# A change to a kernel

A Trainium2 kernel in Tile for eight cores. Each change is traced through the code before it is run; then its result is given, and at the end why.

## The inputs

From the reference program:

~~~python
kernel_name = 'mk_decoder_postln_d1_seqx_r8_e45917'
~~~

The reference program's inputs, by name, type and shape, before any split over the cores:

~~~text
x: bfloat16 [4, 256, 128]
ctx_1024: bfloat16 [4, 512, 128]
L0_attn_Wq: bfloat16 [128, 128]
L0_attn_bq: bfloat16 [128]
L0_attn_Wk: bfloat16 [128, 128]
L0_attn_bk: bfloat16 [128]
L0_attn_Wv: bfloat16 [128, 128]
L0_attn_bv: bfloat16 [128]
L0_attn_Wo: bfloat16 [128, 128]
L0_attn_bo: bfloat16 [128]
L0_xattn_Wq: bfloat16 [128, 128]
L0_xattn_bq: bfloat16 [128]
L0_xattn_Wk: bfloat16 [128, 128]
L0_xattn_bk: bfloat16 [128]
L0_xattn_Wv: bfloat16 [128, 128]
L0_xattn_bv: bfloat16 [128]
L0_ffn_Wr: bfloat16 [8, 128]
L0_ffn_br: bfloat16 [8]
L0_ffn_W1: bfloat16 [8, 512, 128]
L0_ffn_b1: bfloat16 [8, 512]
L0_ffn_W2: bfloat16 [8, 128, 512]
L0_ffn_b2: bfloat16 [8, 128]
~~~

## The kernel

This version passes the check below.

~~~python
import numpy as np
import ml_dtypes
import concourse.bass as bass
from concourse import mybir
BF = mybir.dt.bfloat16
F32 = mybir.dt.float32
U32 = mybir.dt.uint32
ALU = mybir.AluOpType
ACT = mybir.ActivationFunctionType
ET = mybir.EngineType
G8 = [list(range(8))]
AX = mybir.AxisListType
EPS = 1e-5
def input_shard_spec():
    batch = ("core_a", "core_b")
    every = ("core_a", "core_b", "hbm")
    return {
        "x": (batch, None, None),
        "ctx_1024": (batch, None, None),
        "L0_ffn_W1": (every, None, None),
        "L0_ffn_W2": (every, None, None),
        "L0_ffn_b1": (every, None),
    }
ISQ = float(1.0 / np.sqrt(8.0))
REPS = float(np.sqrt(128.0 * EPS))
R128 = float(np.sqrt(128.0))
LIM_LO = 1e-25
LIM_HI = 1e25
def _tables():
    eye = np.eye(128)
    cen = eye - 1.0 / 128
    drop = eye.copy()
    drop[:, 0] -= 1.0
    drop[0, :] = 0.0
    eps = np.full((128, 2), EPS)
    eps[:, 0] = np.asarray(eps[:, 0], dtype=ml_dtypes.bfloat16).astype(np.float64)
    eps[:, 1] = EPS - eps[:, 0]
    tab_b = np.concatenate([cen, drop, eps, np.ones((128, 1)), np.full((128, 1), -1.0 / 128)], axis=1)
    io = np.broadcast_to(np.arange(8, dtype=np.float64)[None, :], (128, 8))
    row = np.arange(128)
    m = np.zeros((128, 2, 192))
    for p in range(2):
        for cc in range(2):
            key = 2 * (64 * cc + row % 64) + row // 64
            i = np.arange(128) if cc == 0 else np.arange(64, 128)
            delta = (2 * i + p)[None, :] - key[:, None]
            lg = np.where(delta > 0, -0.25 * np.log(np.maximum(delta, 1).astype(np.float64)), 0.0)
            m[:, p, 128 * cc : 128 * cc + len(i)] = np.where(delta < 0, -1e30, lg / ISQ)
    tab_a = np.concatenate([io, m.reshape(128, 384)], axis=1)
    return tab_a.astype(ml_dtypes.bfloat16), tab_b.astype(ml_dtypes.bfloat16)
def kernel(tc, ins, outs):
    nc = tc.nc
    out = outs[0]
    tab_a, tab_b = _tables()
    tab_a_d = nc.inline_tensor(tab_a, name="tab_a")
    tab_b_d = nc.inline_tensor(tab_b, name="tab_b")
    mm = nc.tensor.matmul
    tp = nc.tensor.transpose
    dve = nc.vector
    act = nc.scalar
    pool = nc.gpsimd
    with (
        tc.tile_pool(name="sb", bufs=1) as sb,
        tc.tile_pool(name="ps", bufs=1, space=bass.MemoryType.PSUM) as ps,
        tc.manual_schedule(engines={ET.PE, ET.Activation, ET.DVE, ET.SP, ET.Pool}),
    ):
        def S(shape, dt, name):
            return sb.tile(shape, dt, name=name, tag=name)
        def big(name, shape=(128, 512), dt=F32):
            return ps.tile(list(shape), dt, name=name, tag="big", bufs=4)
        def misc(name, shape, dt=F32):
            return ps.tile(list(shape), dt, name=name, tag="misc", bufs=3)
        dum = ps.tile([128, 512], F32, name="dum", tag="dum", bufs=1)
        x = S([128, 2, 128], BF, "x")
        ta = S([128, 392], BF, "ta")
        hm = S([128, 4], F32, "hm")
        w1n = S([128, 4], BF, "w1n")
        onet = S([128, 128], BF, "onet")
        epst = S([128, 128], BF, "epst")
        tb = S([128, 260], BF, "tb")
        wq = S([128, 128], BF, "wq")
        wk = S([128, 128], BF, "wk")
        wv = S([128, 128], BF, "wv")
        wo = S([128, 128], BF, "wo")
        w1 = S([128, 4, 128], BF, "w1")
        w2 = S([128, 128, 4], BF, "w2")
        ctx = S([128, 4, 128], BF, "ctx")
        wqx = S([128, 128], BF, "wqx")
        wkx = S([128, 128], BF, "wkx")
        wvx = S([128, 128], BF, "wvx")
        wrp = S([128, 128], BF, "wrp")
        b1 = S([128, 4], BF, "b1")
        bq = S([128, 1], BF, "bq")
        bv = S([128, 1], BF, "bv")
        bo = S([128, 1], BF, "bo")
        bqx = S([128, 1], BF, "bqx")
        bkx = S([128, 1], BF, "bkx")
        bvx = S([128, 1], BF, "bvx")
        b2p = S([128, 128], BF, "b2p")
        brp = S([1, 9], BF, "brp")
        ident_t = S([128, 128], BF, "ident_t")
        ident = ident_t[:]
        wrs = S([128, 9], BF, "wrs")
        dmk = S([128, 1], F32, "dmk")
        wz = S([128, 512], BF, "wz")
        va = S([128, 2, 16, 9], BF, "va")
        pc1 = S([128, 16, 128], BF, "pc1")
        ohp = S([128, 128], BF, "ohp")
        col = lambda k: ins[k].rearrange("(p o) -> p o", o=1)
        row = lambda k: ins[k].rearrange("(o d) -> o d", o=1)
        ld = nc.sync.dma_start
        pl = pool.dma_start
        act.preload_act_table_set("natural_log_exp_and_others")
        with nc.allow_non_contiguous_dma(reason="bias columns"):
            ld(out=x[:], in_=ins["x"][0].rearrange("(p c) d -> p c d", c=2))
            pt = nc.tensor.partition_id() % 2
            pl(out=bq[:], in_=col("L0_attn_bq"))
            pl(out=b1[:], in_=ins["L0_ffn_b1"][0].rearrange("(p c) -> p c", c=4))
            pool.memset(ident, 0.0)
            pool.affine_select(
                out=ident, in_=ident, compare_op=ALU.not_equal, fill=1.0, base=0,
                pattern=[[-1, 128]], channel_multiplier=1,
            )
            dve.memset(wz[:], 0.0)
            dve.memset(brp[:], 0.0)
            dve.memset(brp[0:1, 8:9], 1.0)
            dve.memset(wrp[:], 0.0)
            dve.memset(b2p[:], 0.0)
            dve.memset(ohp[:], 0.0)
            dve.memset(onet[:], 1.0)
            dve.memset(wrs[:], 0.0)
            dve.memset(dmk[:], 1.0)
            dve.memset(dmk[0:1, :], 0.0)
            dve.memset(epst[:], EPS)
            dve.memset(va[:], 1.0)
            pv = dve.partition_id() % 2
            dve.memset(pc1[:, 0:8, 0:64], 0.0)
            dve.tensor_reduce(hm[:], ident.rearrange("p (j h e) -> p h j e", j=4, h=4), axis=AX.XY, op=ALU.add)
            ld(out=wq[:], in_=ins["L0_attn_Wq"][:, :])
            ld(out=wk[:], in_=ins["L0_attn_Wk"][:, :])
            ld(out=ta[:], in_=tab_a_d[:, :])
            ld(out=w1[:], in_=ins["L0_ffn_W1"][0].rearrange("(p c) d -> p c d", c=4))
            ld(out=wv[:], in_=ins["L0_attn_Wv"][:, :])
            ld(out=ctx[:], in_=ins["ctx_1024"][0].rearrange("(p c) d -> p c d", c=4))
            ld(out=wqx[:], in_=ins["L0_xattn_Wq"][:, :])
            ld(out=wkx[:], in_=ins["L0_xattn_Wk"][:, :])
            ld(out=w2[:], in_=ins["L0_ffn_W2"][0].rearrange("d (p c) -> d p c", c=4))
            ld(out=wvx[:], in_=ins["L0_xattn_Wv"][:, :])
            ld(out=tb[:], in_=tab_b_d[:, :])
            ld(out=wo[:], in_=ins["L0_attn_Wo"][:, :])
            ld(out=brp[0:1, 0:8], in_=row("L0_ffn_br"))
            ld(out=wrp[0:8, :], in_=ins["L0_ffn_Wr"][:, :])
            ld(out=bkx[:], in_=col("L0_xattn_bk"))
            ld(out=bvx[:], in_=col("L0_xattn_bv"))
            ld(out=b2p[0:8, :], in_=ins["L0_ffn_b2"][:, :])
            pl(out=bqx[:], in_=col("L0_xattn_bq"))
            pool.tensor_scalar(w1n[:], w1[:, :, 0], -1.0, None, op0=ALU.mult)
            pool.tensor_tensor(w1[:, :, 0], w1[:, :, 0], b1[:], op=ALU.add)
            pl(out=bv[:], in_=col("L0_attn_bv"))
            wqm = S([128, 128], BF, "wqm")
            pool.tensor_tensor(wqm[:], wqx[:], wqx[:, 0:1].to_broadcast([128, 128]), op=ALU.subtract)
            pool.tensor_copy(wqm[:, 0:1], bqx[:])
            pl(out=bo[:], in_=col("L0_attn_bo"))
        iota8 = ta[:, 0:8]
        msks = ta[:, 8:392].rearrange("p (v f) -> p v f", v=2)
        cen = tb[:, 0:128]
        drop = tb[:, 128:256]
        ones_l = tb[:, 258:259].to_broadcast([128, 128])
        eps_l = [tb[:, 256 + k : 257 + k].to_broadcast([128, 128]) for k in range(2)]
        nmean = tb[:, 259:260]
        def warm(n, cols=512):
            for _ in range(n):
                mm(dum[:, 0:cols], lhsT=wz[:, 0:128], rhs=wz[:, 0:cols], start=True, stop=True)
        warm(1)
        warm(2, 128)
        xT = S([128, 2, 2, 64], BF, "xT")
        xps = []
        for c in range(2):
            t = misc("xt_ps%d" % c, [128, 128], BF)
            tp(t[:], x[:, c, :], ident)
            xps.append(t)
        warm(4, 128)
        act.copy(xT[:, :, 0, :], xps[0][:].rearrange("p (k i) -> p k i", k=2))
        dve.tensor_copy(xT[:, :, 1, :], xps[1][:].rearrange("p (k i) -> p k i", k=2))
        q_ps = misc("q_ps", [128, 128])
        xq = xT[:, :, bass.ds(pt, 1), :].rearrange("p k c i -> p (k c) i")
        mm(q_ps[:], lhsT=wq[:], rhs=xq, start=True, stop=True)
        k_ps = misc("k_ps", [128, 256])
        mm(k_ps[:], lhsT=wk[:], rhs=xT[:].rearrange("p k c i -> p (k c i)"), start=True, stop=True)
        qm = S([128, 4, 128], BF, "qm")
        kT = S([128, 2, 128], BF, "kT")
        mk = S([128, 1, 192], BF, "mk")
        mx = S([128, 1, 128], BF, "mx")
        xo = S([128, 2, 1, 64], BF, "xo")
        bqf = S([128, 1], F32, "bqf")
        dve.tensor_copy(bqf[:], bq[:])
        act.copy(kT[:, 0, :], k_ps[:, 0:128])
        act.copy(kT[:, 1, :], k_ps[:, 128:256])
        for h in (0, 2):
            dve.scalar_tensor_tensor(
                qm[:, h : h + 2, :],
                q_ps[:].unsqueeze(1).to_broadcast([128, 2, 128]),
                bqf[:, 0:1],
                hm[:, h : h + 2].unsqueeze(2).to_broadcast([128, 2, 128]),
                op0=ALU.add,
                op1=ALU.mult,
            )
        dve.tensor_copy(mk[:], msks[:, bass.ds(pv, 1), :])
        dve.memset(pc1[:, 8:16, 0:64], 0.0)
        dve.tensor_copy(xo[:], xT[:, :, bass.ds(pv, 1), :])
        w1_ps = misc("w1_ps", [128, 4, 128])
        m1 = S([128, 4, 128], BF, "m1")
        m2 = S([128, 512], BF, "m2")
        we1 = S([128, 8, 512], BF, "we1")
        we2 = S([128, 8, 512], BF, "we2")
        def w1_prep(c):
            mm(w1_ps[:, c, :], lhsT=w1[:, c, :], rhs=ident, start=(c == 0), stop=False, skip_group_check=True)
            mm(w1_ps[:, c, :], lhsT=w1n[:, c : c + 1].to_broadcast([128, 128]), rhs=ident, start=False, stop=True, skip_group_check=True)
        warm(4, 128)
        hd = lambda j: slice(4 * j, 4 * j + 4)
        pc0 = S([128, 16, 128], BF, "pc0")
        s0 = [[big("s0_0", [128, 2, 128]), misc("s0_0b", [128, 2, 128])]] + [big("s0_%d" % j, [128, 4, 128]) for j in (1, 2, 3)]
        def sc0(j, t, h0, h1):
            mm(t[:], lhsT=kT[32 * j : 32 * j + 32, 0, :], rhs=qm[32 * j : 32 * j + 32, h0:h1, :], start=True, stop=True)
        def exp0(j):
            act.activation(pc0[:, hd(j), :], s0[j][:], ACT.Exp, scale=ISQ)
        def decay(j, eng=dve):
            eng.tensor_tensor(pc0[:, hd(j), :], pc0[:, hd(j), :], mx[:].to_broadcast([128, 4, 128]), op=ALU.mult)
        sc0(0, s0[0][0], 0, 2)
        sc0(0, s0[0][1], 2, 4)
        for j in (1, 2, 3):
            sc0(j, s0[j], 0, 4)
        for c in range(4):
            w1_prep(c)
        v_ps = misc("v_ps", [128, 2, 128])
        for cc in range(2):
            mm(v_ps[:, cc, :], lhsT=xT[:, cc, :, :].rearrange("p c i -> p (c i)"), rhs=wv[:], start=(cc == 0), stop=True, skip_group_check=True)
        for h in (0, 2):
            if h == 2:
                act.activation(mx[:], mk[:, :, 0:128], ACT.Exp, scale=ISQ)
            act.activation(pc0[:, h : h + 2, :], s0[0][h // 2][:], ACT.Exp, scale=ISQ)
        for j in range(1, 4):
            exp0(j)
        decay(0)
        dve.tensor_copy(m1[:], w1_ps[:])
        dve.tensor_copy(va[:, :, :, 0:8], v_ps[:].rearrange("p c (h e) -> p c h e", e=8))
        decay(1)
        s1 = [big("s1_%d" % j, [128, 4, 64]) for j in range(3)] + [misc("s1_3", [128, 4, 64])]
        def pre1(j):
            mm(s1[j][:], lhsT=ident, rhs=mk[:, :, 128:192].to_broadcast([128, 4, 64]), start=True, stop=False)
        def sc1(j):
            mm(s1[j][:], lhsT=kT[32 * j : 32 * j + 32, 1, :], rhs=qm[32 * j : 32 * j + 32, :, 64:128], start=False, stop=True)
        def exp1(j):
            act.activation(pc1[:, hd(j), 64:128], s1[j][:], ACT.Exp, scale=ISQ)
        ctw_ps = big("ctw_ps", [128, 640], BF)
        ctw = S([128, 640], BF, "ctw")
        cT = ctw[:, 0:512]
        wvT = ctw[:, 512:640]
        aux_ps = ps.tile([128, 144], F32, name="aux_ps", tag="dum", bufs=1)
        oA = misc("oA", [128, 12, 9])
        oB = misc("oB", [128, 4, 9])
        ob = lambda h: oA[:, h, :] if h < 12 else oB[:, h - 12, :]
        def av(j, cc):
            pc = pc0 if cc == 0 else pc1
            for h in range(4 * j, 4 * j + 4):
                mm(ob(h), lhsT=pc[:, h, :], rhs=va[:, cc, h, :], start=(cc == 0 and h in (0, 12)), stop=(cc == 1), skip_group_check=True)
        am = S([128, 128], BF, "am")
        gb = S([128, 1], F32, "gb")
        wrT = S([128, 8], BF, "wrT")
        mcol = S([128, 1], BF, "mcol")
        bof = S([128, 1], BF, "bof")
        rd = S([128, 16], F32, "rd")
        rng = S([128, 2, 16], F32, "rng")
        okc = S([128, 1], BF, "okc")
        flg = S([1, 1], mybir.dt.int32, "flg")
        on = S([128, 16, 8], BF, "on")
        wom = S([128, 1], F32, "wom")
        womb = S([128, 1], BF, "womb")
        mm(aux_ps[:, 0:128], lhsT=wkx[:], rhs=wqx[:], start=True, stop=True, skip_group_check=True)
        mm(aux_ps[:, 128:129], lhsT=wkx[:], rhs=bqx[:], start=False, stop=True, skip_group_check=True)
        pre1(0)
        pre1(1)
        sc1(0)
        sc1(1)
        decay(2, pool)
        pre1(3)
        pre1(2)
        sc1(2)
        sc1(3)
        mm(aux_ps[:, 130:131], lhsT=wvx[:], rhs=nmean, start=False, stop=True, skip_group_check=True)
        mm(aux_ps[:, 129:130], lhsT=wo[:], rhs=bv[:], start=False, stop=True, skip_group_check=True)
        av(0, 0)
        for c in range(4):
            tp(ctw_ps[:, 128 * c : 128 * c + 128], ctx[:, c, :], ident)
        tp(ctw_ps[:, 512:640], wvx[:], ident)
        av(1, 0)
        decay(3)
        for j in range(4):
            exp1(j)
        act.copy(ctw[:], ctw_ps[:])
        dve.tensor_reduce(wom[:], wo[:], axis=AX.X, op=ALU.add)
        dve.tensor_scalar(am[:], aux_ps[:, 0:128], aux_ps[:, 0:1], None, op0=ALU.subtract)
        dve.tensor_copy(am[:, 0:1], aux_ps[:, 128:129])
        av(0, 1)
        av(3, 0)
        av(1, 1)
        av(2, 0)
        av(2, 1)
        av(3, 1)
        w2_ps = big("w2_ps", [128, 4, 128])
        for c in range(4):
            mm(w2_ps[:, c, :], lhsT=w2[:, :, c], rhs=cen, start=(c == 0), stop=True, skip_group_check=True)
        mm(aux_ps[:, 132:140], lhsT=wrp[:], rhs=ident[:, 0:8], start=False, stop=True, skip_group_check=True)
        with tc.collective(replica_groups=G8, shared_outs=[we1[:], we2[:]], sems=2) as cc_:
            r1, r2 = cc_.sems
            i1 = cc_.remote_dma_broadcast_einops(we1[:], m1[:].rearrange("p c f -> p (c f)"), remote_sem=r1, repeat="R p f -> S p R f")
            dve.reciprocal(rd[:, 0:12], oA[:, :, 8])
            dve.reciprocal(rd[:, 12:16], oB[:, :, 8])
            dve.tensor_tensor(on[:, 0:12, :], oA[:, :, 0:8], rd[:, 0:12].unsqueeze(2).to_broadcast([128, 12, 8]), op=ALU.mult)
            dve.tensor_tensor(on[:, 12:16, :], oB[:, :, 0:8], rd[:, 12:16].unsqueeze(2).to_broadcast([128, 4, 8]), op=ALU.mult)
            dve.tensor_copy(mcol[:], aux_ps[:, 130:131])
            dve.tensor_tensor(bof[:], aux_ps[:, 129:130], bo[:], op=ALU.add)
            dve.tensor_scalar(womb[:], wom[:], -1.0 / 128, None, op0=ALU.mult)
            dve.tensor_scalar(rng[:, 0, :], rd[:], LIM_LO, None, op0=ALU.is_ge)
            gb_ps = big("gb_ps", [128, 1])
            mm(gb_ps[:], lhsT=wqm[:], rhs=bkx[:], start=True, stop=True)
            act.copy(gb[:], gb_ps[:])
            act.copy(m2[:], w2_ps[:].rearrange("p c f -> p (c f)"))
            i2 = cc_.remote_dma_broadcast_einops(we2[:], m2[:], remote_sem=r2, repeat="R p f -> S p R f")
            cc_.wait_inc(r1, i1, acquire=[we1[:]])
            cc_.wait_inc(r2, i2, acquire=[we2[:]])
        g_ps = big("g_ps", [128, 512])
        mm(g_ps[:], lhsT=am[:], rhs=cT, start=True, stop=True)
        g = S([128, 512], BF, "g")
        act.activation(g[:], g_ps[:], ACT.Identity, bias=gb[:, 0:1])
        vx = S([128, 4, 128], BF, "vx")
        vxp = [big("vx_ps%d" % h, [128, 2, 128]) for h in range(2)]
        def vxmm(k):
            t = vxp[k // 2][:, k % 2, :]
            ck = cT[:, 128 * k : 128 * k + 128]
            mm(t, lhsT=ck, rhs=wvT, start=(k % 2 == 0), stop=False, skip_group_check=True)
            mm(t, lhsT=ck, rhs=mcol[:, 0:1].to_broadcast([128, 128]), start=False, stop=False, skip_group_check=True)
            mm(t, lhsT=bvx[:, 0:1].to_broadcast([128, 128]), rhs=cen, start=False, stop=True, skip_group_check=True)
        vxmm(0)
        oT_ps = misc("oT_ps", [128, 128], BF)
        oT = S([128, 128], BF, "oT")
        tp(oT_ps[:], on[:].rearrange("p h e -> p (h e)"), ident)
        dve.tensor_copy(oT[:], oT_ps[:])
        vcT_ps = misc("vcT_ps", [128, 128])
        mm(vcT_ps[:], lhsT=cen, rhs=xo[:].rearrange("p k c i -> p (k c i)"), start=True, stop=False)
        mm(vcT_ps[:], lhsT=cen, rhs=bof[:, 0:1].to_broadcast([128, 128]), start=False, stop=False)
        ss1_ps = misc("ss1_ps", [128, 128])
        for k in range(2):
            mm(ss1_ps[:], lhsT=eps_l[k], rhs=onet[:], start=(k == 0), stop=False)
        vxmm(1)
        mm(vcT_ps[:], lhsT=womb[:, 0:1].to_broadcast([128, 128]), rhs=oT[:], start=False, stop=False)
        mm(vcT_ps[:], lhsT=wo[:], rhs=oT[:], start=False, stop=True)
        sq1 = S([128, 128], BF, "sq1")
        vtT = S([128, 128], BF, "vtT")
        act.activation(sq1[:], vcT_ps[:], ACT.Square)
        dve.tensor_copy(vx[:, 0:2, :], vxp[0][:])
        dve.tensor_copy(vtT[:], vcT_ps[:])
        dve.tensor_copy(wrT[:], aux_ps[:, 132:140])
        dve.tensor_copy(wrs[:, 0:8], aux_ps[:, 132:140])
        dve.tensor_copy(wrs[0:1, 0:9], brp[0:1, 0:9])
        dve.scalar_tensor_tensor(rng[:, 1, :], rd[:], LIM_HI, rng[:, 0, :], op0=ALU.is_le, op1=ALU.mult, accum_out=okc[:, 0:1])
        vxmm(2)
        mm(ss1_ps[:], lhsT=ones_l, rhs=sq1[:], start=False, stop=True)
        vxmm(3)
        act.activation(ss1_ps[0:1, :], ss1_ps[0:1, :], ACT.Ln, scale=1.0 / 128)
        act.activation(vtT[0:1, :], ss1_ps[0:1, :], ACT.Exp, scale=0.5)
        dve.tensor_copy(vx[:, 2:4, :], vxp[1][:])
        b2m = S([128, 2], F32, "b2m")
        b2c = S([128, 128], BF, "b2c")
        wu = ps.tile([128, 512], F32, name="wu_ps", tag="dum", bufs=1)
        def warm2(n):
            for _ in range(n):
                mm(wu[:, 0:128], lhsT=wz[:, 0:128], rhs=wz[:, 0:128], start=True, stop=True)
        ok_ps = misc("ok_ps", [128, 1])
        mm(ok_ps[:], lhsT=ones_l, rhs=okc[:], start=True, stop=True)
        dve.tensor_scalar(flg[:], ok_ps[0:1, :], 2047.5, None, op0=ALU.is_lt)
        warm2(1)
        z = S([128, 4, 128], BF, "z")
        for c in range(4):
            z_ps = big("z_ps%d" % c, [128, 128])
            mm(z_ps[:], lhsT=g[:, 128 * c : 128 * c + 128], rhs=vtT[:], start=True, stop=True)
            if c % 2 == 0:
                act.activation(z[:, c, :], z_ps[:], ACT.Relu)
            else:
                dve.tensor_scalar(z[:, c, :], z_ps[:], 0.0, None, op0=ALU.max)
        dve.tensor_reduce(b2m[:, 0:1], b2p[:], axis=AX.X, op=ALU.add)
        dve.tensor_scalar(b2m[:, 1:2], b2m[:, 0:1], -1.0 / 128, None, op0=ALU.mult)
        dve.tensor_scalar(b2c[:], b2p[:], b2m[:, 1:2], None, op0=ALU.add)
        uT_ps = misc("uT_ps", [128, 128])
        mm(uT_ps[:], lhsT=drop, rhs=vtT[:], start=True, stop=False)
        u_ps = misc("u_ps", [128, 137])
        mm(u_ps[:, 0:128], lhsT=vtT[:], rhs=drop, start=True, stop=False, skip_group_check=True)
        ss2_ps = misc("ss2_ps", [128, 128])
        for k in range(2):
            mm(ss2_ps[:], lhsT=eps_l[k], rhs=sq1[:], start=(k == 0), stop=False)
        mm(ss2_ps[:], lhsT=eps_l[0], rhs=epst[:], start=False, stop=False)
        warm2(1)
        for c in range(4):
            mm(uT_ps[:], lhsT=vx[:, c, :], rhs=z[:, c, :], start=False, stop=(c == 3))
        sq2 = S([128, 128], BF, "sq2")
        utT = S([128, 128], BF, "utT")
        utl = S([128, 128], BF, "utl")
        uth = S([128, 128], BF, "uth")
        act.activation(sq2[:], uT_ps[:], ACT.Square)
        act.activation(uth[:], uT_ps[:], ACT.Copy, scale=dmk[:, 0:1])
        dve.tensor_copy(utT[:], uT_ps[:])
        dve.tensor_tensor(utl[:], uT_ps[:], uth[:], op=ALU.subtract)
        for c in range(2):
            mm(u_ps[:, 0:128], lhsT=z[:, c, :], rhs=vx[:, c, :], start=False, stop=False, skip_group_check=True)
        warm2(2)
        mm(ss2_ps[:], lhsT=ones_l, rhs=sq2[:], start=False, stop=True)
        act.activation(ss2_ps[0:1, :], ss2_ps[0:1, :], ACT.Ln, scale=1.0 / 128)
        act.activation(utT[0:1, :], ss2_ps[0:1, :], ACT.Exp, scale=0.5)
        for c in range(2, 4):
            mm(u_ps[:, 0:128], lhsT=z[:, c, :], rhs=vx[:, c, :], start=False, stop=(c == 3), skip_group_check=True)
        warm2(3)
        lg_ps = u_ps[:, 128:137]
        mm(lg_ps[:, 0:8], lhsT=utl[:], rhs=wrT[:], start=False, stop=False, skip_group_check=True)
        mm(lg_ps, lhsT=utT[:], rhs=wrs[:], start=False, stop=True, skip_group_check=True)
        hs = [S([128, 4, 128], BF, "hs%d" % e) for e in range(8)]
        hp = [None] * 8
        for e in range(7):
            hp[e] = big("h_ps%d" % e, [128, 4, 128])
        hp7 = [big("h_ps7%d" % k, [128, 2, 128]) for k in range(2)]
        us = S([128, 128], F32, "us")
        s2c = S([128, 1], F32, "s2c")
        m8 = S([128, 8], F32, "m8")
        i8 = S([128, 8], U32, "i8")
        oh = S([128, 8], F32, "oh")
        ohb = S([128, 8], BF, "ohb")
        acc = S([128, 129], F32, "acc")
        accs = [S([128, 128], F32, "accA"), S([128, 128], F32, "accB")]
        ohT = S([128, 128], BF, "ohT")
        utm = S([128, 4, 128], BF, "utm")
        def hid(e):
            r = utT[:] if e < 4 else utm[:, e - 4, :]
            for c in range(4):
                mm(hp[e][:, c, :], lhsT=we1[:, e, 128 * c : 128 * c + 128], rhs=r, start=(c == 0), stop=True, skip_group_check=True)
        def yy(e, y=None, start=True, stop=True):
            if y is None:
                y = misc("y%d" % e, [128, 128])
            for c in range(4):
                mm(y[:], lhsT=hs[e][:, c, :], rhs=we2[:, e, 128 * c : 128 * c + 128], start=(start and c == 0), stop=(stop and c == 3))
            return y
        def comb(e, y, dst, prev):
            dve.scalar_tensor_tensor(dst, y[:], oh[:, e : e + 1], prev, op0=ALU.mult, op1=ALU.add)
        def relu_a(e):
            act.activation(hs[e][:], hp[e][:], ACT.Relu)
        def relu_d(e):
            dve.tensor_scalar(hs[e][:], hp[e][:], 0.0, None, op0=ALU.max)
        hid(0)
        dve.max(m8[:], lg_ps[:, 0:8])
        dve.max_index(i8[:], m8[:], lg_ps[:, 0:8])
        dve.tensor_copy(s2c[:], lg_ps[:, 8:9])
        idx = i8[:, 0:1].to_broadcast([128, 8])
        dve.tensor_tensor(ohb[:], iota8, idx, op=ALU.is_equal)
        dve.tensor_tensor(oh[:], iota8, idx, op=ALU.is_equal)
        pool.tensor_scalar(ohp[:, 0:8], oh[:], s2c[:, 0:1], None, op0=ALU.mult)
        dve.tensor_scalar(acc[:, 128:129], s2c[:], REPS, None, op0=ALU.mult)
        dve.tensor_copy(us[:], u_ps[:, 0:128])
        for e in range(3):
            relu_a(e)
            if e == 2:
                mk_ps = ps.tile([128, 4, 128], F32, name="mk_ps", tag="dum", bufs=1)
                for k in range(4):
                    mm(mk_ps[:, k, :], lhsT=ohb[:, 4 + k : 5 + k].to_broadcast([128, 128]), rhs=ident, start=(k == 0), stop=True, skip_group_check=True)
            hid(e + 1)
        relu_a(3)
        for k in (0, 2):
            dve.tensor_tensor(utm[:, k : k + 2, :], mk_ps[:, k : k + 2, :], utT[:].unsqueeze(1).to_broadcast([128, 2, 128]), op=ALU.mult)
        y0 = yy(0)
        comb(0, y0, accs[0][:], us[:])
        y1 = yy(1)
        dve.tensor_scalar(accs[1][:], y1[:], oh[:, 1:2], None, op0=ALU.mult)
        hid(4)
        relu_a(4)
        hid(5)
        y2 = yy(2)
        comb(2, y2, accs[0][:], accs[0][:])
        relu_d(5)
        hid(6)
        relu_a(6)
        redo_flag = nc.values_load(
            flg[0:1, 0:1],
            engines={ET.PE, ET.Activation, ET.DVE},
            skip_runtime_bounds_check_because="the flag is only compared with zero",
        )
        y3 = yy(3)
        oh_ps = ps.tile([128, 128], F32, name="oh_ps", tag="dum", bufs=1)
        mm(oh_ps[:], lhsT=ohp[:], rhs=ident, start=True, stop=True)
        act.copy(ohT[:], oh_ps[:])
        for c in range(4):
            mm(hp7[c // 2][:, c % 2, :], lhsT=we1[:, 7, 128 * c : 128 * c + 128], rhs=utm[:, 3, :], start=(c % 2 == 0), stop=True, skip_group_check=True)
        act.activation(hs[7][:, 0:2, :], hp7[0][:], ACT.Relu)
        dve.tensor_scalar(hs[7][:, 2:4, :], hp7[1][:], 0.0, None, op0=ALU.max)
        comb(3, y3, accs[1][:], accs[1][:])
        dve.tensor_tensor(accs[0][:], accs[0][:], accs[1][:], op=ALU.add)
        yl = yy(4, stop=False)
        yy(5, yl, start=False, stop=False)
        mm(yl[:], lhsT=ohT[:], rhs=b2c[:], start=False, stop=False)
        yy(6, yl, start=False, stop=False)
        yy(7, yl, start=False)
        dve.tensor_tensor(acc[:, 0:128], yl[:], accs[0][:], op=ALU.add)
        ss3 = S([128, 1], F32, "ss3")
        sqj = S([128, 129], F32, "sqj")
        sd = S([128, 2], F32, "sd")
        dve.scalar_tensor_tensor(sqj[:], acc[:], 1.0, acc[:], op0=ALU.mult, op1=ALU.mult, accum_out=ss3[:, 0:1])
        act.activation(sd[:, 1:2], ss3[:, 0:1], ACT.Ln)
        act.activation(sd[:, 0:1], sd[:, 1:2], ACT.Exp, scale=-0.5)
        fin = S([128, 128], BF, "fin")
        dve.tensor_scalar(fin[:], acc[:, 0:128], sd[:, 0:1], R128, op0=ALU.mult, op1=ALU.mult)
        with tc.If(redo_flag != 0):
            mk1 = S([128, 128], BF, "f_mk1")
            dve.memset(mk1[:, 0:64], -1e30)
            dve.tensor_copy(mk1[:, 64:128], mk[:, 0, 128:192])
            mks = [mk[:, 0, 0:128], mk1[:]]
            nones = S([128, 128], BF, "f_nones")
            dve.memset(nones[:], -1.0)
            mx16 = S([128, 16], F32, "f_max")
            mhi = S([128, 4, 128], BF, "f_mhi")
            mlo = S([128, 4, 128], BF, "f_mlo")
            mdg = S([128, 4, 128], F32, "f_mdg")
            fp0 = S([128, 16, 128], BF, "f_p0")
            fp1 = S([128, 16, 128], BF, "f_p1")
            fps = [fp0, fp1]
            for j in range(4):
                r = slice(32 * j, 32 * j + 32)
                for h in range(4):
                    t = big("f_s%d_%d" % (j, h), [128, 2, 128])
                    for c in range(2):
                        mm(t[:, c, :], lhsT=mks[c], rhs=ident, start=(c == 0), stop=False, skip_group_check=True)
                    for c in range(2):
                        mm(t[:, c, :], lhsT=qm[r, h, :], rhs=kT[r, c, :], start=False, stop=True, skip_group_check=True)
                    dve.tensor_reduce(mx16[:, 4 * j + h : 4 * j + h + 1], t[:], axis=AX.XY, op=ALU.max)
            for j in range(4):
                r = slice(32 * j, 32 * j + 32)
                for h in range(4):
                    dve.tensor_scalar(mdg[:, h, :], ident, mx16[:, 4 * j + h : 4 * j + h + 1], None, op0=ALU.mult)
                dve.tensor_copy(mhi[:], mdg[:])
                dve.tensor_tensor(mlo[:], mdg[:], mhi[:], op=ALU.subtract)
                for c in range(2):
                    t = big("f_e%d_%d" % (j, c), [128, 4, 128])
                    mm(t[:], lhsT=nones[:], rhs=mhi[:], start=True, stop=False)
                    mm(t[:], lhsT=nones[:], rhs=mlo[:], start=False, stop=False)
                    mm(t[:], lhsT=ident, rhs=mks[c].unsqueeze(1).to_broadcast([128, 4, 128]), start=False, stop=False)
                    mm(t[:], lhsT=kT[r, c, :], rhs=qm[r, :, :], start=False, stop=True)
                    act.activation(fps[c][:, hd(j), :], t[:], ACT.Exp, scale=ISQ)
            fo = misc("f_o", [128, 16, 9])
            for c in range(2):
                for h in range(16):
                    mm(fo[:, h, :], lhsT=fps[c][:, h, :], rhs=va[:, c, h, :], start=(c == 0 and h == 0), stop=(c == 1), skip_group_check=True)
            dve.reciprocal(rd[:], fo[:, :, 8])
            dve.tensor_tensor(on[:], fo[:, :, 0:8], rd[:].unsqueeze(2).to_broadcast([128, 16, 8]), op=ALU.mult)
            foT = misc("f_oT", [128, 128], BF)
            tp(foT[:], on[:].rearrange("p h e -> p (h e)"), ident)
            dve.tensor_copy(oT[:], foT[:])
            fvc = misc("f_vc", [128, 128])
            mm(fvc[:], lhsT=cen, rhs=xo[:].rearrange("p k c i -> p (k c i)"), start=True, stop=False)
            mm(fvc[:], lhsT=cen, rhs=bof[:, 0:1].to_broadcast([128, 128]), start=False, stop=False)
            mm(fvc[:], lhsT=womb[:, 0:1].to_broadcast([128, 128]), rhs=oT[:], start=False, stop=False)
            mm(fvc[:], lhsT=wo[:], rhs=oT[:], start=False, stop=True)
            fss = misc("f_ss1", [128, 128])
            act.activation(sq1[:], fvc[:], ACT.Square)
            dve.tensor_copy(vtT[:], fvc[:])
            for k in range(2):
                mm(fss[:], lhsT=eps_l[k], rhs=onet[:], start=(k == 0), stop=False)
            mm(fss[:], lhsT=ones_l, rhs=sq1[:], start=False, stop=True)
            act.activation(fss[0:1, :], fss[0:1, :], ACT.Ln, scale=1.0 / 128)
            act.activation(vtT[0:1, :], fss[0:1, :], ACT.Exp, scale=0.5)
            fz = big("f_z", [128, 4, 128])
            for c in range(4):
                mm(fz[:, c, :], lhsT=g[:, 128 * c : 128 * c + 128], rhs=vtT[:], start=(c == 0), stop=True, skip_group_check=True)
            act.activation(z[:], fz[:], ACT.Relu)
            fuT = misc("f_uT", [128, 128])
            fu = misc("f_u", [128, 137])
            mm(fuT[:], lhsT=drop, rhs=vtT[:], start=True, stop=False)
            for c in range(4):
                mm(fuT[:], lhsT=vx[:, c, :], rhs=z[:, c, :], start=False, stop=(c == 3))
            mm(fu[:, 0:128], lhsT=vtT[:], rhs=drop, start=True, stop=False, skip_group_check=True)
            for c in range(4):
                mm(fu[:, 0:128], lhsT=z[:, c, :], rhs=vx[:, c, :], start=False, stop=(c == 3), skip_group_check=True)
            act.activation(sq2[:], fuT[:], ACT.Square)
            dve.tensor_copy(utT[:], fuT[:])
            dve.tensor_scalar(uth[:], fuT[:], dmk[:, 0:1], None, op0=ALU.mult)
            dve.tensor_tensor(utl[:], fuT[:], uth[:], op=ALU.subtract)
            fss2 = misc("f_ss2", [128, 128])
            for k in range(2):
                mm(fss2[:], lhsT=eps_l[k], rhs=sq1[:], start=(k == 0), stop=False)
            mm(fss2[:], lhsT=eps_l[0], rhs=epst[:], start=False, stop=False)
            mm(fss2[:], lhsT=ones_l, rhs=sq2[:], start=False, stop=True)
            act.activation(fss2[0:1, :], fss2[0:1, :], ACT.Ln, scale=1.0 / 128)
            act.activation(utT[0:1, :], fss2[0:1, :], ACT.Exp, scale=0.5)
            mm(fu[:, 128:136], lhsT=utl[:], rhs=wrT[:], start=False, stop=False, skip_group_check=True)
            mm(fu[:, 128:137], lhsT=utT[:], rhs=wrs[:], start=False, stop=True, skip_group_check=True)
            dve.max(m8[:], fu[:, 128:136])
            dve.max_index(i8[:], m8[:], fu[:, 128:136])
            dve.tensor_copy(s2c[:], fu[:, 136:137])
            dve.tensor_copy(accs[0][:], fu[:, 0:128])
            dve.tensor_tensor(oh[:], iota8, idx, op=ALU.is_equal)
            dve.tensor_scalar(ohp[:, 0:8], oh[:], s2c[:, 0:1], None, op0=ALU.mult)
            dve.tensor_scalar(acc[:, 128:129], s2c[:], REPS, None, op0=ALU.mult)
            foh = misc("f_oh", [128, 128])
            mm(foh[:], lhsT=ohp[:], rhs=ident, start=True, stop=True)
            dve.tensor_copy(ohT[:], foh[:])
            fb2 = misc("f_b2", [128, 128])
            mm(fb2[:], lhsT=ohT[:], rhs=b2c[:], start=True, stop=True)
            dve.tensor_tensor(accs[0][:], fb2[:], accs[0][:], op=ALU.add)
            for e in range(8):
                fh = big("f_h%d" % e, [128, 4, 128])
                for c in range(4):
                    mm(fh[:, c, :], lhsT=we1[:, e, 128 * c : 128 * c + 128], rhs=utT[:], start=(c == 0), stop=True, skip_group_check=True)
                act.activation(hs[e][:], fh[:], ACT.Relu)
                comb(e, yy(e, misc("f_y%d" % e, [128, 128])), accs[0][:], accs[0][:])
            dve.tensor_copy(acc[:, 0:128], accs[0][:])
            dve.scalar_tensor_tensor(sqj[:], acc[:], 1.0, acc[:], op0=ALU.mult, op1=ALU.mult, accum_out=ss3[:, 0:1])
            act.activation(sd[:, 1:2], ss3[:, 0:1], ACT.Ln)
            act.activation(sd[:, 0:1], sd[:, 1:2], ACT.Exp, scale=-0.5)
            dve.tensor_scalar(fin[:], acc[:, 0:128], sd[:, 0:1], R128, op0=ALU.mult, op1=ALU.mult)
        og = S([128, 8, 128], BF, "og")
        with tc.collective(replica_groups=G8, shared_outs=[og[:]], sems=2) as cc_:
            incs = []
            for k in range(2):
                r = slice(64 * k, 64 * k + 64)
                incs.append(cc_.remote_dma_broadcast_einops(og[r, :, :], fin[r, :], remote_sem=cc_.sems[k], repeat="R p f -> S p R f"))
            for k in range(2):
                cc_.wait_inc(cc_.sems[k], incs[k], acquire=[og[64 * k : 64 * k + 64, :, :]])
        ov = out.rearrange("b (i p) d -> i b (p d)", p=2)
        gv = og[:].rearrange("i (b p) d -> i b (p d)", p=2)
        nc.sync.dma_start(out=ov, in_=gv)
~~~

## The check

Each version is built for the chip and then run in the instruction-level simulator with its race detector on. The run must end, and the outputs must be finite and agree with the reference within bounds. A version can fail by a data race, a semaphore race, a deadlock, NaN or inf, wrong values, a read of memory that it has not written, or a refusal by the build. The simulator fills memory that was never written with NaN and refuses most reads of bytes that still belong to an earlier tile. Tile gives a tile its slot at its first write; tiles of one tag take their slots in the order in which the code first writes them, while other ready work may be reordered; a deadlock over slots is found when the kernel is built. The race detector takes semaphore waits and drains, with what follows from them, as order. Queue order serves between TensorE's matmuls and transposes, except in the row-tile case below; on another engine it does not order a compute instruction's write after an earlier compute instruction's read, whatever the distance. It also counts as data races, when nothing orders them, two engines on one PSUM bank and 32-partition quadrant, reads included; two matmuls from different row tiles of one tiling mode into one bank and quadrant; and two Pool instructions in which different Q7 cores both read or both write the same 16 partitions, the cores being counted from each operand's start partition. A wait on an engine's compute instruction covers its earlier compute instructions. Most reads of SBUF or PSUM bytes last written under another tensor's name are refused, padding included.

## Change 1, to the kernel above

~~~diff
--- before.py
+++ after.py
@@ -148,10 +148,11 @@
             ld(out=wvx[:], in_=ins["L0_xattn_Wv"][:, :])
             ld(out=tb[:], in_=tab_b_d[:, :])
             ld(out=wo[:], in_=ins["L0_attn_Wo"][:, :])
+            ld(out=bkx[:], in_=col("L0_xattn_bk"))
+            ld(out=bvx[:], in_=col("L0_xattn_bv"))
+            ld(out=bo[:], in_=col("L0_attn_bo"))
             ld(out=brp[0:1, 0:8], in_=row("L0_ffn_br"))
             ld(out=wrp[0:8, :], in_=ins["L0_ffn_Wr"][:, :])
-            ld(out=bkx[:], in_=col("L0_xattn_bk"))
-            ld(out=bvx[:], in_=col("L0_xattn_bv"))
             ld(out=b2p[0:8, :], in_=ins["L0_ffn_b2"][:, :])
             pl(out=bqx[:], in_=col("L0_xattn_bq"))
             pool.tensor_scalar(w1n[:], w1[:, :, 0], -1.0, None, op0=ALU.mult)
@@ -160,7 +161,6 @@
             wqm = S([128, 128], BF, "wqm")
             pool.tensor_tensor(wqm[:], wqx[:], wqx[:, 0:1].to_broadcast([128, 128]), op=ALU.subtract)
             pool.tensor_copy(wqm[:, 0:1], bqx[:])
-            pl(out=bo[:], in_=col("L0_attn_bo"))
         iota8 = ta[:, 0:8]
         msks = ta[:, 8:392].rearrange("p (v f) -> p v f", v=2)
         cen = tb[:, 0:128]
@@ -208,6 +208,7 @@
         dve.tensor_copy(mk[:], msks[:, bass.ds(pv, 1), :])
         dve.memset(pc1[:, 8:16, 0:64], 0.0)
         dve.tensor_copy(xo[:], xT[:, :, bass.ds(pv, 1), :])
+        s0b = misc("s0_0b", [128, 2, 128])
         w1_ps = misc("w1_ps", [128, 4, 128])
         m1 = S([128, 4, 128], BF, "m1")
         m2 = S([128, 512], BF, "m2")
@@ -219,7 +220,7 @@
         warm(4, 128)
         hd = lambda j: slice(4 * j, 4 * j + 4)
         pc0 = S([128, 16, 128], BF, "pc0")
-        s0 = [[big("s0_0", [128, 2, 128]), misc("s0_0b", [128, 2, 128])]] + [big("s0_%d" % j, [128, 4, 128]) for j in (1, 2, 3)]
+        s0 = [[big("s0_0", [128, 2, 128]), s0b]] + [big("s0_%d" % j, [128, 4, 128]) for j in (1, 2, 3)]
         def sc0(j, t, h0, h1):
             mm(t[:], lhsT=kT[32 * j : 32 * j + 32, 0, :], rhs=qm[32 * j : 32 * j + 32, h0:h1, :], start=True, stop=True)
         def exp0(j):
@@ -245,14 +246,14 @@
         dve.tensor_copy(m1[:], w1_ps[:])
         dve.tensor_copy(va[:, :, :, 0:8], v_ps[:].rearrange("p c (h e) -> p c h e", e=8))
         decay(1)
-        s1 = [big("s1_%d" % j, [128, 4, 64]) for j in range(3)] + [misc("s1_3", [128, 4, 64])]
+        s1 = [big("s1_%d" % j, [128, 4, 64]) for j in range(4)]
         def pre1(j):
             mm(s1[j][:], lhsT=ident, rhs=mk[:, :, 128:192].to_broadcast([128, 4, 64]), start=True, stop=False)
         def sc1(j):
             mm(s1[j][:], lhsT=kT[32 * j : 32 * j + 32, 1, :], rhs=qm[32 * j : 32 * j + 32, :, 64:128], start=False, stop=True)
         def exp1(j):
             act.activation(pc1[:, hd(j), 64:128], s1[j][:], ACT.Exp, scale=ISQ)
-        ctw_ps = big("ctw_ps", [128, 640], BF)
+        ctw_ps = misc("ctw_ps", [128, 640], BF)
         ctw = S([128, 640], BF, "ctw")
         cT = ctw[:, 0:512]
         wvT = ctw[:, 512:640]
@@ -279,20 +280,20 @@
         mm(aux_ps[:, 0:128], lhsT=wkx[:], rhs=wqx[:], start=True, stop=True, skip_group_check=True)
         mm(aux_ps[:, 128:129], lhsT=wkx[:], rhs=bqx[:], start=False, stop=True, skip_group_check=True)
         pre1(0)
+        for c in range(4):
+            tp(ctw_ps[:, 128 * c : 128 * c + 128], ctx[:, c, :], ident)
         pre1(1)
         sc1(0)
         sc1(1)
         decay(2, pool)
-        pre1(3)
         pre1(2)
         sc1(2)
+        tp(ctw_ps[:, 512:640], wvx[:], ident)
+        mm(aux_ps[:, 130:131], lhsT=wvx[:], rhs=nmean, start=False, stop=True, skip_group_check=True)
+        pre1(3)
         sc1(3)
-        mm(aux_ps[:, 130:131], lhsT=wvx[:], rhs=nmean, start=False, stop=True, skip_group_check=True)
+        av(0, 0)
         mm(aux_ps[:, 129:130], lhsT=wo[:], rhs=bv[:], start=False, stop=True, skip_group_check=True)
-        av(0, 0)
-        for c in range(4):
-            tp(ctw_ps[:, 128 * c : 128 * c + 128], ctx[:, c, :], ident)
-        tp(ctw_ps[:, 512:640], wvx[:], ident)
         av(1, 0)
         decay(3)
         for j in range(4):
@@ -301,16 +302,17 @@
         dve.tensor_reduce(wom[:], wo[:], axis=AX.X, op=ALU.add)
         dve.tensor_scalar(am[:], aux_ps[:, 0:128], aux_ps[:, 0:1], None, op0=ALU.subtract)
         dve.tensor_copy(am[:, 0:1], aux_ps[:, 128:129])
+        w2_ps = big("w2_ps", [128, 4, 128])
+        gb_ps = big("gb_ps", [128, 1])
         av(0, 1)
+        av(1, 1)
+        mm(gb_ps[:], lhsT=wqm[:], rhs=bkx[:], start=True, stop=True)
         av(3, 0)
-        av(1, 1)
         av(2, 0)
         av(2, 1)
         av(3, 1)
-        w2_ps = big("w2_ps", [128, 4, 128])
         for c in range(4):
             mm(w2_ps[:, c, :], lhsT=w2[:, :, c], rhs=cen, start=(c == 0), stop=True, skip_group_check=True)
-        mm(aux_ps[:, 132:140], lhsT=wrp[:], rhs=ident[:, 0:8], start=False, stop=True, skip_group_check=True)
         with tc.collective(replica_groups=G8, shared_outs=[we1[:], we2[:]], sems=2) as cc_:
             r1, r2 = cc_.sems
             i1 = cc_.remote_dma_broadcast_einops(we1[:], m1[:].rearrange("p c f -> p (c f)"), remote_sem=r1, repeat="R p f -> S p R f")
@@ -322,8 +324,6 @@
             dve.tensor_tensor(bof[:], aux_ps[:, 129:130], bo[:], op=ALU.add)
             dve.tensor_scalar(womb[:], wom[:], -1.0 / 128, None, op0=ALU.mult)
             dve.tensor_scalar(rng[:, 0, :], rd[:], LIM_LO, None, op0=ALU.is_ge)
-            gb_ps = big("gb_ps", [128, 1])
-            mm(gb_ps[:], lhsT=wqm[:], rhs=bkx[:], start=True, stop=True)
             act.copy(gb[:], gb_ps[:])
             act.copy(m2[:], w2_ps[:].rearrange("p c f -> p (c f)"))
             i2 = cc_.remote_dma_broadcast_einops(we2[:], m2[:], remote_sem=r2, repeat="R p f -> S p R f")
@@ -341,7 +341,6 @@
             mm(t, lhsT=ck, rhs=wvT, start=(k % 2 == 0), stop=False, skip_group_check=True)
             mm(t, lhsT=ck, rhs=mcol[:, 0:1].to_broadcast([128, 128]), start=False, stop=False, skip_group_check=True)
             mm(t, lhsT=bvx[:, 0:1].to_broadcast([128, 128]), rhs=cen, start=False, stop=True, skip_group_check=True)
-        vxmm(0)
         oT_ps = misc("oT_ps", [128, 128], BF)
         oT = S([128, 128], BF, "oT")
         tp(oT_ps[:], on[:].rearrange("p h e -> p (h e)"), ident)
@@ -352,7 +351,7 @@
         ss1_ps = misc("ss1_ps", [128, 128])
         for k in range(2):
             mm(ss1_ps[:], lhsT=eps_l[k], rhs=onet[:], start=(k == 0), stop=False)
-        vxmm(1)
+        vxmm(0)
         mm(vcT_ps[:], lhsT=womb[:, 0:1].to_broadcast([128, 128]), rhs=oT[:], start=False, stop=False)
         mm(vcT_ps[:], lhsT=wo[:], rhs=oT[:], start=False, stop=True)
         sq1 = S([128, 128], BF, "sq1")
@@ -364,8 +363,10 @@
         dve.tensor_copy(wrs[:, 0:8], aux_ps[:, 132:140])
         dve.tensor_copy(wrs[0:1, 0:9], brp[0:1, 0:9])
         dve.scalar_tensor_tensor(rng[:, 1, :], rd[:], LIM_HI, rng[:, 0, :], op0=ALU.is_le, op1=ALU.mult, accum_out=okc[:, 0:1])
+        mm(aux_ps[:, 132:140], lhsT=wrp[:], rhs=ident[:, 0:8], start=False, stop=True, skip_group_check=True)
+        vxmm(1)
+        mm(ss1_ps[:], lhsT=ones_l, rhs=sq1[:], start=False, stop=True)
         vxmm(2)
-        mm(ss1_ps[:], lhsT=ones_l, rhs=sq1[:], start=False, stop=True)
         vxmm(3)
         act.activation(ss1_ps[0:1, :], ss1_ps[0:1, :], ACT.Ln, scale=1.0 / 128)
         act.activation(vtT[0:1, :], ss1_ps[0:1, :], ACT.Exp, scale=0.5)
@@ -625,10 +626,11 @@
         with tc.collective(replica_groups=G8, shared_outs=[og[:]], sems=2) as cc_:
             incs = []
             for k in range(2):
-                r = slice(64 * k, 64 * k + 64)
+                r = slice(0, 72) if k == 0 else slice(72, 128)
                 incs.append(cc_.remote_dma_broadcast_einops(og[r, :, :], fin[r, :], remote_sem=cc_.sems[k], repeat="R p f -> S p R f"))
             for k in range(2):
-                cc_.wait_inc(cc_.sems[k], incs[k], acquire=[og[64 * k : 64 * k + 64, :, :]])
+                cc_.wait_inc(cc_.sems[k], incs[k], acquire=[og[0:72, :, :] if k == 0 else og[72:128, :, :]])
         ov = out.rearrange("b (i p) d -> i b (p d)", p=2)
         gv = og[:].rearrange("i (b p) d -> i b (p d)", p=2)
-        nc.sync.dma_start(out=ov, in_=gv)
+        nc.sync.dma_start(out=ov[0:72], in_=gv[0:72])
+        pool.dma_start(out=ov[72:128], in_=gv[72:128])
~~~

### Trace

1. The hunks in order.
   - Loads: `bkx` and `bvx` move ahead of `brp` and `wrp`; `bo` moves from the Pool queue to SP.
   - `s0b = misc("s0_0b", ...)` is declared earlier and used in `s0`.
   - `s1_3` goes from tag misc to big; `ctw_ps` goes from big to misc.
   - The context transposes, the `wvx` transpose, `nmean`, `pre1(3)` and `av(0, 0)` are reordered on TensorE.
   - `w2_ps` and `gb_ps` are declared earlier; the `gb_ps` matmul moves between `av(1, 1)` and `av(3, 0)`; `av(1, 1)` precedes `av(3, 0)`.
   - The matmul into `aux_ps[:, 132:140]` leaves its place before the first collective.
   - `vxmm(0)` moves to the former place of `vxmm(1)`.
   - After the `rng`/`okc` instruction come the `aux_ps[:, 132:140]` matmul, `vxmm(1)`, the last `ss1_ps` matmul, `vxmm(2)`, `vxmm(3)`.
   - The final broadcast splits at partition 72 instead of 64, and the output store becomes two DMAs, on SP and Pool.

2. Loads. `bo` is still written by a DMA under its own name before `dve.tensor_tensor(bof[:], aux_ps[:, 129:130], bo[:], ...)`. It is a plain bf16 to bf16 copy, which the SP queue can do. `bkx` and `bvx` are written before their matmuls. This closes on the `ld(...)` lines.

3. Misc slots (3). First writes run `xt_ps0`, `xt_ps1`, `q_ps`, `k_ps`, `s0_0b`, `w1_ps`, `v_ps`, `ctw_ps`, `oA`, `oB`, `oT_ps`. The earlier `misc("s0_0b")` call does not take a slot; the first write `sc0(0, s0[0][1], 2, 4)` does, and it was already ahead of `w1_prep`. `k_ps` needs `xt_ps0`, released by `act.copy(xT[:, :, 0, :], ...)`. `s0_0b` needs `xt_ps1`, `w1_ps` needs `q_ps`, `v_ps` needs `k_ps`; all readers stand earlier in the code. `ctw_ps` needs `s0_0b`, released by the h == 2 Exp. `oA` needs `w1_ps`, released by `dve.tensor_copy(m1[:], ...)`; `oB` at `av(3, 0)` needs `v_ps`, released by the `va` copy. `oT_ps` needs `ctw_ps`, released by `act.copy(ctw[:], ...)`. No cycle. 640 bf16 columns are 1280 bytes, inside one 2 KiB bank.

4. Big slots (4). First writes run `s0_0`, `s0_1`, `s0_2`, `s0_3`, `s1_0`, `s1_1`, `s1_2`, `s1_3`, `gb_ps`, `w2_ps`, `g_ps`, `vx_ps0`, `vx_ps1`, `z_ps0`. `s1_j` follows `s0_j`, released by the Exp of j. `gb_ps` is written before `w2_ps`, whatever the declaration order, and needs `s1_0`, released by `exp1(0)`. `exp1(0)` waits only on `sc1(0)`, earlier on TensorE. `w2_ps` follows `s1_1`, `g_ps` follows `s1_2`, `vx_ps0` follows `s1_3`, `vx_ps1` follows `gb_ps` after `act.copy(gb[:], gb_ps[:])`. None waits on something behind it, so a slot deadlock does not appear.

5. Do the reordered transposes or row-tile matmuls share a bank? `ctw_ps` has a bank of its own. Each `s1[j]` is its own bank: `pre1(j)` uses the full array and `sc1(j)` row tile j. Between `pre1(0)` and `sc1(0)` stand only transposes into `ctw_ps` and `pre1(1)` into another bank, so the start flag of one cannot clear the accumulation bits of another; the Trainium skill's PSUM page confines a clear to the output's bank. Closed.

6. `gb_ps` matmul early: it reads `wqm`, finished by `pool.tensor_copy(wqm[:, 0:1], bqx[:])`, and `bkx`, loaded. `av(1, 1)` needs `pc1` from `exp1(1)`; `va` is ready. Closed.

7. The `aux_ps[:, 132:140]` matmul. Who reads those columns? `dve.tensor_copy(wrT[:], aux_ps[:, 132:140])` and `dve.tensor_copy(wrs[:, 0:8], aux_ps[:, 132:140])`. Both lines stand before the new place of `mm(aux_ps[:, 132:140], lhsT=wrp[:], ...)`, which follows the `rng`/`okc` instruction. Is there another earlier write to these columns? The remaining writes to `aux_ps` are 0:128, 128:129, 130:131 and 129:130. None covers 132:140.

8. What do the bytes hold at that read? `aux_ps` takes the single slot of tag dum after `dum`, and `warm(1)` wrote all 512 columns of `dum`. So fp32 columns 132 to 139 were last written under `dum`'s name. Dependencies follow code order, so the later matmul is made to wait for the copies, not the reverse. With the manual schedule the DVE stream keeps the written order too. The read meets bytes of an earlier tile, on every schedule.

9. The same test for `vxmm`. `vxmm(k)` writes `vxp[k // 2][:, k % 2, :]`, so k = 0 writes half 0 and k = 1 half 1 of `vx_ps0`, while k = 2, 3 fill `vx_ps1`. The reader `dve.tensor_copy(vx[:, 0:2, :], vxp[0][:])` is outside the hunks, directly after the `sq1` Square and before `vtT`. Now only `vxmm(0)` precedes it; `vxmm(1)` stands after the `rng` line.

10. So the copy reads fp32 columns 128 to 255 of `vx_ps0` with nothing written there by that tile. By step 4 the slot last held `s1_3`, [128, 4, 64], which is 256 columns, all written by `pre1(3)`. Those bytes still carry `s1_3`'s name. This is a second premature read, and it comes earlier in the DVE stream than the `wrT` copy.

11. Does either fault become a deadlock or a race first? The `vx` copy needs `vxmm(0)` only, whose inputs `mcol`, `cT`, `wvT`, `bvx` and `cen` are ready, so it runs. `vxmm(1)` then waits for the copy as a write after a read in one bank. Likewise `aux_ps`. The accesses are ordered, only in the wrong direction. `vx[:, 2:4, :]` is copied after `vxmm(3)`, which is in order.

12. `ss1_ps`: the eps matmuls, then `sq1` with `ones_l`, stand before the Ln. Closed by `mm(ss1_ps[:], lhsT=ones_l, rhs=sq1[:], ...)` ahead of the `act.activation(ss1_ps[0:1, :], ...)` line.

13. The final split: 0:72 and 72:128 cover 128 partitions with no overlap, and the `acquire` ranges match the sends, each with its own semaphore. The two stores read the same ranges and write disjoint rows of `ov`. Nothing breaks there, and it lies behind the faults above.

14. Weighing: slots, banks and the final split close. Two readers precede their only writers: the `vx` copy over half 1 of `vx_ps0`, and the `wrT`/`wrs` copies over `aux_ps` columns 132 to 139. Both are certain on every schedule. The first met is expected to be the `vx` copy, refused as a read of bytes that belong to `s1_3`; the `wrT` copy would fail the same way. The forecast is a failing read of memory the tile has not written.

Verdict before the run: it reads memory that it has not written, or goes out of bounds (chance of passing: 2 in 100).

### Result

The version read memory that it had not written, or went out of bounds.

~~~text
concourse.bass_interp.WorkerFailure: Worker process crashed during simulation: 1 (exit code 1), 2 (exit code 1), 3 (exit code 1), 4 (exit code 1), 5 (exit code 1), 6 (exit code 1), 7 (exit code 1), 8 (exit code 1)
Worker 1 raised RuntimeError: Attempt to read data for psum tensor vx_ps0_370 (id: 24) accessed memory that's potentially conflicting with
- s1_3_264 (line 70, id: 16)
(The other workers' errors are in this exception's `raised`, and on stderr.)
~~~

## Trying a fix

Step 10 found it: the message's `vx_ps0_370` (id 24) is `vxp[0]`, and `s1_3_264` (id 16) the slot's earlier tile, read by the early `vx` copy. Steps 7 and 8 found the same slip on `aux_ps[:, 132:140]`. Both sets of copies must follow their matmuls, which stay moved.

~~~diff
--- before.py
+++ after.py
@@ -358,12 +358,12 @@
         vtT = S([128, 128], BF, "vtT")
         act.activation(sq1[:], vcT_ps[:], ACT.Square)
-        dve.tensor_copy(vx[:, 0:2, :], vxp[0][:])
         dve.tensor_copy(vtT[:], vcT_ps[:])
+        dve.scalar_tensor_tensor(rng[:, 1, :], rd[:], LIM_HI, rng[:, 0, :], op0=ALU.is_le, op1=ALU.mult, accum_out=okc[:, 0:1])
+        mm(aux_ps[:, 132:140], lhsT=wrp[:], rhs=ident[:, 0:8], start=False, stop=True, skip_group_check=True)
         dve.tensor_copy(wrT[:], aux_ps[:, 132:140])
         dve.tensor_copy(wrs[:, 0:8], aux_ps[:, 132:140])
         dve.tensor_copy(wrs[0:1, 0:9], brp[0:1, 0:9])
-        dve.scalar_tensor_tensor(rng[:, 1, :], rd[:], LIM_HI, rng[:, 0, :], op0=ALU.is_le, op1=ALU.mult, accum_out=okc[:, 0:1])
-        mm(aux_ps[:, 132:140], lhsT=wrp[:], rhs=ident[:, 0:8], start=False, stop=True, skip_group_check=True)
         vxmm(1)
+        dve.tensor_copy(vx[:, 0:2, :], vxp[0][:])
         mm(ss1_ps[:], lhsT=ones_l, rhs=sq1[:], start=False, stop=True)
         vxmm(2)
~~~

Each copy now follows every matmul into the columns it reads. `wu_ps` still takes the dum slot after the `wrs` copy, and `z_ps2` the slot of `vx_ps0` after the `vx` copy, so no slot cycle appears. The `wrs` row from `brp` stays last. The remaining risk is the unequal final broadcast, 72 and 56 partitions, which the first fault kept from running; its ranges match, so a pass is expected. Chance of passing: 87 in 100.

The patched version passed the check.

The pass confirms the two moved sets of copies together, and with them the 72 and 56 partition split; no run tested the `aux_ps` move alone, and the patched version was not run on a chip. The patch cures the fault. The matmuls keep the change's places. Given up is the early place of the copies: the `wrT` and `wrs` copies now follow the `rng` instruction, and the `vx` copy follows them.

## Why change 1 failed

The deciding rule comes from the check: most reads of bytes last written under another tensor's name are refused, and the `vx` copy's read is one of them. Dependencies follow code order, so a reader never waits for a matmul written behind it. Before the change, `vxmm(0)`, `vxmm(1)` and the `wrp` matmul all stood before their copies. On a chip, by the code, half of `vx[:, 0:2, :]` would hold old self-attention scores, feeding `uT_ps` and `u_ps`.

The trace in hindsight. The forecast was right. Steps 9 and 10 decided it, and they hold. Steps 7 and 8 found a second fault of the same kind; the failing run stopped before it, so no message reports that fault. The slot orders of steps 3 and 4 hold on recount, and the patched version keeps them. Its pass also bears out steps 2 and 13 on the `bo` load and the 72/56 split, under the simulator only.

To carry over. When matmuls that fill parts of one PSUM tile are moved later, find every reader of those parts, including those in unchanged lines, and check that the writers of all that it reads still stand before it.
